# Moving the one-hot ramp and edge weights from SBUF to PSUM, and merging paired transpose banks and their semaphores in both layers

A Trainium2 kernel in raw Bass, reviewed for correctness before it was run.

## The reference

~~~python
import numpy as np
import jax
import jax.numpy as jnp
def _softmax(x, axis=-1):
    return jax.nn.softmax(x, axis=axis)
def _gelu(x):
    return jax.nn.gelu(x, approximate=True)
def _silu(x):
    return jax.nn.silu(x)
def _sigmoid(x):
    return jax.nn.sigmoid(x)
def _layernorm(x, axis=-1, eps=1e-05):
    m = jnp.mean(x, axis=axis, keepdims=True)
    v = jnp.var(x, axis=axis, keepdims=True)
    return (x - m) / jnp.sqrt(v + eps)
def _scatter_add(tgt, idx, src, axis=0):
    return tgt.at[idx].add(src)
def _segment_sum(src, seg, n):
    return jax.ops.segment_sum(src, seg, n)
kernel_name = 'mk_gnn_resnorm_d2_gnn_r8_e57a64'
def setup_inputs(seed: int=0):
    np.random.seed(seed)
    _w = jnp.asarray
    def _rec_inputs():
        import jax
        import jax.numpy as jnp
        _gk = jax.random.key(seed)
        x = -0.0005121 + 1.001 * jax.random.normal(jax.random.fold_in(_gk, 1), (12500, 64), jnp.float32)
        src = jax.random.randint(jax.random.fold_in(_gk, 2), (400000,), 0, 12500, jnp.int32)
        dst = jax.random.randint(jax.random.fold_in(_gk, 3), (400000,), 0, 12500, jnp.int32)
        _o = jnp.argsort(dst, stable=True)
        src = src[_o]
        dst = dst[_o]
        return (x, src, dst)
    x, src, dst = _rec_inputs()
    def _L0_gnn_setup():
        import jax, jax.numpy as jnp
        import numpy as np
        N_NODES = 6250
        NEG_SLOPE = 0.01
        key = jax.random.key(seed)
        ks = jax.random.split(key, 5)
        N, E, D = (N_NODES, 100000, 64)
        x = jax.random.normal(ks[0], (N, D), dtype=jnp.float32)
        edge_index = jax.random.randint(ks[1], (2, E), 0, N, dtype=jnp.int64)
        W1 = jax.random.normal(ks[2], (2 * D, D), dtype=jnp.float32) * (1.0 / np.sqrt(2 * D))
        b1 = jnp.zeros((D,), dtype=jnp.float32)
        W2 = jax.random.normal(ks[3], (D, D), dtype=jnp.float32) * (1.0 / np.sqrt(D))
        b2 = jnp.zeros((D,), dtype=jnp.float32)
        return {'x': x, 'edge_index': edge_index, 'W1': W1, 'b1': b1, 'W2': W2, 'b2': b2}
    _L0_gnn_all = _L0_gnn_setup()
    _L0_gnn_in = {k: v for k, v in _L0_gnn_all.items() if k in ('W1', 'b1', 'W2', 'b2')}
    del _L0_gnn_all
    def _L1_gnn_setup():
        import jax, jax.numpy as jnp
        import numpy as np
        DIM = 64
        HEADS = 4
        N_NODES = 6250
        N_EDGES = 100000
        NEG_SLOPE = 0.2
        key = jax.random.key(seed)
        k1, k2, k3, k4, k5 = jax.random.split(key, 5)
        meta_x = jax.random.normal(k1, (N_NODES, DIM), dtype=jnp.float32)
        meta_edge_index = jax.random.randint(k2, (2, N_EDGES), 0, N_NODES, dtype=jnp.int64)
        glorot = float(np.sqrt(2.0 / (DIM + HEADS * DIM)))
        W = jax.random.normal(k3, (DIM, HEADS * DIM), dtype=jnp.float32) * glorot
        att_src = jax.random.normal(k4, (1, HEADS, DIM), dtype=jnp.float32) * glorot
        att_dst = jax.random.normal(k5, (1, HEADS, DIM), dtype=jnp.float32) * glorot
        bias = jnp.zeros((DIM,), dtype=jnp.float32)
        return {'meta_x': meta_x, 'meta_edge_index': meta_edge_index, 'W': W, 'att_src': att_src, 'att_dst': att_dst, 'bias': bias}
    _L1_gnn_all = _L1_gnn_setup()
    _L1_gnn_in = {k: v for k, v in _L1_gnn_all.items() if k in ('W', 'att_src', 'att_dst', 'bias')}
    del _L1_gnn_all
    return {'x': x, 'src': src, 'dst': dst, 'L0_gnn_W1': _L0_gnn_in['W1'], 'L0_gnn_b1': _L0_gnn_in['b1'], 'L0_gnn_W2': _L0_gnn_in['W2'], 'L0_gnn_b2': _L0_gnn_in['b2'], 'L1_gnn_W': _L1_gnn_in['W'], 'L1_gnn_att_src': _L1_gnn_in['att_src'], 'L1_gnn_att_dst': _L1_gnn_in['att_dst'], 'L1_gnn_bias': _L1_gnn_in['bias']}
def reference(x, src, dst, L0_gnn_W1, L0_gnn_b1, L0_gnn_W2, L0_gnn_b2, L1_gnn_W, L1_gnn_att_src, L1_gnn_att_dst, L1_gnn_bias):
    import jax
    import jax.numpy as jnp
    def _L0_gnn_ref(x, edge_index, W1, b1, W2, b2):
        import jax, jax.numpy as jnp
        import numpy as np
        N_NODES = 6250
        NEG_SLOPE = 0.01
        src = edge_index[0]
        dst = edge_index[1]
        x_i = x[dst]
        x_j = x[src]
        msg_in = jnp.concatenate([x_i, x_j - x_i], axis=-1)
        h = jax.nn.leaky_relu(msg_in @ W1 + b1, NEG_SLOPE)
        h = jax.nn.leaky_relu(h @ W2 + b2, NEG_SLOPE)
        out = jax.ops.segment_sum(h, dst, num_segments=x.shape[0])
        return out
    def _L1_gnn_ref(meta_x, meta_edge_index, W, att_src, att_dst, bias):
        import jax, jax.numpy as jnp
        import numpy as np
        DIM = 64
        HEADS = 4
        N_NODES = 6250
        N_EDGES = 100000
        NEG_SLOPE = 0.2
        N = meta_x.shape[0]
        loops = jnp.arange(N, dtype=meta_edge_index.dtype)
        edge = jnp.concatenate([meta_edge_index, jnp.stack([loops, loops])], axis=1)
        src, dst = (edge[0], edge[1])
        x = (meta_x @ W).reshape(N, HEADS, DIM)
        a_src = jnp.sum(x * att_src, axis=-1)
        a_dst = jnp.sum(x * att_dst, axis=-1)
        logits = a_src[src] + a_dst[dst]
        logits = jax.nn.leaky_relu(logits, NEG_SLOPE)
        seg_max = jax.ops.segment_max(logits, dst, num_segments=N)
        ex = jnp.exp(logits - seg_max[dst])
        seg_sum = jax.ops.segment_sum(ex, dst, num_segments=N)
        alpha = ex / (seg_sum[dst] + 1e-16)
        msg = x[src] * alpha[:, :, None]
        out = jax.ops.segment_sum(msg, dst, num_segments=N)
        return out.mean(axis=1) + bias
    edge_index = jnp.stack([src, dst])
    x = _layernorm(x + _L0_gnn_ref(x, edge_index, L0_gnn_W1, L0_gnn_b1, L0_gnn_W2, L0_gnn_b2), axis=-1)
    x = _layernorm(x + _L1_gnn_ref(x, edge_index, L1_gnn_W, L1_gnn_att_src, L1_gnn_att_dst, L1_gnn_bias), axis=-1)
    return x
_drawn_inputs = setup_inputs
def setup_inputs(seed=0):
    import zlib
    import numpy as np
    out = dict(_drawn_inputs(seed))
    spreads = {'L0_gnn_b1': (0.0, 0.1), 'L0_gnn_b2': (0.0, 0.1), 'L1_gnn_bias': (0.0, 0.1)}
    factors = {'L1_gnn_att_src': 4.224, 'L1_gnn_att_dst': 8.0}
    for name, (base, spread) in spreads.items():
        noise = np.random.default_rng([zlib.crc32(name.encode()), seed]).standard_normal(out[name].shape)
        drawn = base * np.exp(spread * noise) if base else spread * noise
        out[name] = jnp.asarray(drawn.astype(out[name].dtype))
    for name, factor in factors.items():
        out[name] = (out[name] * factor).astype(out[name].dtype)
    return out
~~~

## The kernel before

This version passed the check below.

Parts that the change does not touch are left out, as marked.

~~~python
import concourse.bass as bass
from concourse import mybir
from contextlib import ExitStack
N, E, D, H = 12500, 400000, 64, 4
P = 128
NB = -(-N // P)
LAST = N - (NB - 1) * P
TG = 8
GE = TG * P
GS = 8
TS = TG * GS
NT = E // P
NG = -(-E // GE)
NS = -(-NG // GS)
G = NS * GS
T = G * TG
EP = T * P
XW = D + 1 + H
UW = H * (D + 1)
YW = UW + H + 1
BIG = 2.0 ** 100
STEPS = G + NB - 1
PAST = GS + 3
AHEAD = PAST - 1
BF = 3 * D
PADNODE = 1000000
NC = -(-NT // P)
RL = NT - (NC - 1) * P
NU = -(-NC // 4)
NCH = 7
BC = NB // NCH
LN_OPS = 7
EPS = 1e-5
def build(nc, x, src, dst, W1, b1, W2, b2, W, att_src, att_dst, bias, out, q_dram, x_dram, srcT_dram,
          dstT_dram, dst_dram):
    f32, i32, bf16 = mybir.dt.float32, mybir.dt.int32, mybir.dt.bfloat16
    ALU, ACT, AX = mybir.AluOpType, mybir.ActivationFunctionType, mybir.AxisListType
    ds = bass.ds
    ctx = ExitStack()
    with ctx:
        def sb(name, shape, dt=f32):
            return ctx.enter_context(nc.sbuf_tensor(name, shape, dt))
        def sem(name):
            return ctx.enter_context(nc.semaphore(name))
# ... lines 45 to 47 left out
        S = sb("S", [P, 4 * TG, P], bf16)
        ST = sb("ST", [P, TG, P], bf16)
        Y = sb("Y", [P, TG, YW])
# ... lines 51 to 57 left out
        edgeM = sb("edgeM", [P, 2 * TS, H])
        edgeE = sb("edgeE", [P, 2 * TS, H + 1])
        edgeA = sb("edgeA", [P, TG, 32])
        ident = sb("ident", [P, P])
        identb = sb("identb", [P, P], bf16)
        iotaf = rowX[:, 0:P]
        iota = sb("iota", [P, P], bf16)
        blk = sb("blk", [P, NB])
        Bt = sb("Bt", [1, AHEAD + G + 1], i32)
        rel = sb("rel", [P, TG], bf16)
        adst = sb("adst", [P, NB, H])
        adp = sb("adp", [P, NB, 3, H], bf16)
        Mx = sb("Mx", [P, NB, H])
        adx = sb("adx", [P, TG, H])
        zz = sb("zz", [P, 2, TG, H])
        lz = sb("lz", [P, 2, TG, H])
        dw = sb("dw", [P, TG, H])
        wb = sb("wb", [P, TG, H])
        nz = sb("nz", [P, 3, H])
        mnew = sb("mnew", [P, H])
        warm = sb("warm", [P, 2])
        breath = sb("breath", [P, 8])
        dd = sb("dd", [P, 2, H])
        ee = sb("ee", [P, 2, H])
# ... lines 82 to 99 left out
        Yf = Y[:, :, :].rearrange("p t d -> p (t d)")
        b2r = Yf[0:1, 0:2 * TG * D].rearrange("p (a c) -> p a c", a=2)
        b2p = Yf[0:1, 2 * TG * D:2 * TG * D + 3 * TG * D // 2].bitcast(bf16).rearrange("p (k c) -> p k c", k=3)
        pu = ctx.enter_context(nc.psum_tensor("pu", [P, 2 * 512], f32))
        ps = [ctx.enter_context(nc.psum_tensor(f"ps{i}", [P, 512], f32)) for i in range(6)]
        ps += [pu[:, 0:512], pu[:, 512:1024]]
        x0 = state[:, 0:NB * D].rearrange("p (b d) -> p b d", d=D)
        pq = state[:, NB * D:4 * NB * D].bitcast(bf16).rearrange("p (b k c) -> p b k c", k=3, c=2 * D)
        acc = state[:, :].rearrange("p (b h d) -> p b h d", h=H, d=D + 1)
        g0 = big[:, 0:TS * BF].bitcast(bf16).rearrange("p (t k d) -> p t k d", k=3, d=D)
        g0r = big[:, 0:TS * BF].bitcast(bf16).rearrange("p (t d) -> p t d", d=BF)
        g1 = big[:, 0:2 * TS * XW].rearrange("p (t d) -> p t d", d=XW)
        h1 = Yf[:, 0:TG * D].rearrange("p (t d) -> p t d", d=D)
        az1 = Yf[:, TG * D:2 * TG * D].rearrange("p (t d) -> p t d", d=D)
        az2 = Yf[:, 2 * TG * D:3 * TG * D]
        h2 = Yf[:, 3 * TG * D:4 * TG * D]
        h2p = rowX[:, 0:3 * TG * D // 2].bitcast(bf16).rearrange("p (k c) -> p k c", k=3)
        h1T = rowA[:, 0:4 * P].rearrange("p (t e) -> p t e", e=P)
        Sf = S[:, 2 * TG:4 * TG, :].rearrange("p t n -> p (t n)").bitcast(f32).rearrange("p (t n) -> p t n", n=P)
        rows_i = big[:, 0:NC * P].bitcast(i32)
# ... lines 120 to 128 left out
        gath = [[sem(f"gath{l}{p}") for p in range(2)] for l in range(2)]
        row_in = sem("row_in")
        fredge_flatd = sem("fredge_flatd")
        gdone = sem("gdone")
        rested = sem("rested")
        LAGS = [{"rel": 0, "S": 0, "stp0": 0, "stp1": 0, "sts0": 0, "sts1": 0, "z0": 0, "z1": 0, "az0": 0,
                 "az1": 0, "h0": 1, "h1": 1, "htp0": 1, "htp1": 1, "hts0": 1, "hts1": 1, "z2": 1, "az2": 1,
                 "h2": 2, "hi": 2, "rest": 2, "mid": 2, "lo": 3, "U": 3, "us": 4, "acc": 4},
                {"rel": 0, "S": 0, "stp0": 0, "stp1": 0, "sts0": 0, "sts1": 0, "ad": 0, "adx": 1, "zz": 1,
                 "lz": 1, "dw": 1, "w": 1, "sf0": 1, "sf1": 2, "y0": 2, "y1": 2, "U0": 2, "U1": 2, "nz": 3,
                 "nl": 3, "np": 3, "mnew": 3, "dd": 3, "e": 3, "mb": 3, "tm": 3, "old": 3, "acc": 4}]
        L = [{n: sem(f"l{l}_{n}") for n in LAGS[l]} for l in range(2)]
        class Turn:
            def __init__(self, eng, l, sn, r=0, b=0, tail=-1):
                self.eng, self.l, self.sn, self.r, self.b, self.tail = eng, l, sn, r, b, tail
                self.values = {}
            def has(self, lag):
                return lag > self.tail
            def after(self, stage, back):
                if back not in self.values:
                    value = self.sn + (PAST + 1 - back)
                    self.values[back] = value if isinstance(value, int) else self.eng.snap(value)
                self.eng.wait_ge(L[self.l][stage], self.values[back])
# ... lines 152 to 163 left out
        def tails(eng, l, turn):
            for k in range(4):
                turn(Turn(eng, l, STEPS + k, tail=k))
        def prime(eng, l, names):
            for n in names.split():
                eng.sem_inc(L[l][n], PAST - LAGS[l][n])
# ... lines 170 to 265 left out
        def _(pool):
            nc.gpsimd.iota(iotaf[:, :], [[1, P]], base=0, channel_multiplier=0,
                           allow_small_or_imprecise_dtypes=True).then_inc(s["cst"], 1)
            nc.gpsimd.iota(blk[:, :], [[P, NB]], base=0, channel_multiplier=0,
                           allow_small_or_imprecise_dtypes=True).then_inc(s["cst"], 1)
            nc.gpsimd.memset(ident[:, :], 0.0).then_inc(s["idn"], 1)
            pool.wait_ge(s["idn"], 1)
            nc.gpsimd.affine_select(out=ident[:, :], in_=ident[:, :], compare_op=ALU.not_equal, fill=1.0,
                                    base=0, pattern=[[-1, P]], channel_multiplier=1).then_inc(s["idn"], 1)
            pool.sem_inc(rested, 8)
            for l in range(2):
# ... lines 277 to 282 left out
                def gathers(i, q, half):
# ... lines 284 to 289 left out
                    for r in range(GS):
                        pool.wait_ge(L[l]["y1" if l else "z1"], free)
                        apart(pool)
                        for t in range(r * TG, r * TG + TG):
# ... lines 294 to 307 left out
        def _(dve):
# ... lines 309 to 343 left out
            link(v.tensor_copy(b2r[:, 1, :].rearrange("p (t d) -> p t d", d=D),
                               b2r[:, 0:1, 0:D].to_broadcast([1, TG, D])))
            link(v.tensor_copy(b2p[:, 0, :], b2r[:, 1, :]))
            link(v.tensor_tensor(b2r[:, 1, :], b2r[:, 1, :], b2p[:, 0, :], ALU.subtract))
# ... lines 348 to 354 left out
                    dve.wait_ge(t["m"], k + 1)
                    receive(k)
                dve.wait_ge(t["m"], NB // 2)
                receive(NB // 2 - 1)
            dve.wait_ge(s["cst"], 2)
            dve.wait_ge(s["idn"], 2)
            link(v.tensor_copy(iota[:, :], iotaf[:, :]))
            v.tensor_copy(identb[:, :], ident[:, :]).then_inc(s["idb"], 1)
            def give0(k):
                v.tensor_copy(st2[:, :, 0:D], x0[:, ds(k * 2, 2), :]).then_inc(tab0["st"], 1)
            def receive0(k):
                pv = ps[5][:, 0:4 * D].rearrange("p (b c) -> p b c", b=2)
                def part(n):
# ... lines 368 to 377 left out
                return ap[:, h * 4:(h + 1) * 4, :]
            def onehot(k, half, buf):
                k.after("S", 1)
                v.tensor_scalar(rel[:, :], dstc[:, half, ds(k.r * TG, TG)], blk[:, ds(k.b, 1)], None,
                                ALU.subtract).then_inc(L[k.l]["rel"], 1)
                k.after("rel", 0)
                v.tensor_tensor(S[:, ds(buf, TG), :], iota[:, :].unsqueeze(1).to_broadcast([P, TG, P]),
                                rel[:, :].unsqueeze(2).to_broadcast([P, TG, P]),
                                ALU.is_equal).then_inc(L[k.l]["S"], 1)
            blocks = Past(dve, "block", 4, NB - 1)
            def turn0(half):
                m = L[0]
                def turn(k):
# ... lines 391 to 395 left out
                    if k.has(3):
                        k.after("mid", 3)
                        v.tensor_tensor(h2p[:, 2, :], h2, h2p[:, 1, :], ALU.subtract).then_inc(m["lo"], 1)
                    if k.has(0):
                        onehot(k, half, (k.sn % 4) * TG)
                    elif k.has(3):
                        k.after("lo", 3)
                    if k.has(4):
                        b = blocks.back(4 - max(k.tail, 0))
                        k.after("us", 4)
                        v.tensor_tensor(x0[:, ds(b, 1), :], x0[:, ds(b, 1), :], usum[:, :].unsqueeze(1),
                                        ALU.add).then_inc(m["acc"], 1)
                    if k.has(1):
                        for h in range(2):
                            k.after(f"az{h}", 1)
                            v.tensor_tensor(hv(h1, h), ps[4 + h][:, 0:256].rearrange("p (t d) -> p t d", d=D),
                                            hv(az1, h), ALU.max).then_inc(m[f"h{h}"], 1)
                    if k.has(2):
                        k.after("az2", 2)
                        v.tensor_tensor(h2, ps[7][:, :], az2, ALU.max).then_inc(m["h2"], 1)
                        k.after("hi", 2)
                        v.tensor_tensor(h2, h2, h2p[:, 0, :], ALU.subtract).then_inc(m["rest"], 1)
                    if k.has(0):
# ... lines 419 to 421 left out
            def steps0(i, q, half):
                dve.wait_ge(dst_in[half], (q + 1) * 16)
                steps(dve, 0, i, first0, turn0(half))
                dve.sem_inc(fredge_flatd, 1)
            prime(dve, 0, "rel S h0 h1 h2 rest lo us acc")
            dve.sem_inc(fredge_flatd, 2)
            for n in (2, 3, 4, 5, 6, 7):
                link(v.memset(ps[n][:, :], 0.0))
            link(v.memset(rowX[:, :], 0.0))
            dve.wait_ge(s["b2in"], 16)
            link(v.memset(Y[:, :, :], 0.0))
            dve.sem_inc(clean, 1)
            supers(dve, steps0)
# ... lines 435 to 437 left out
            def norm(first, y, o):
                base = first
                with dve.Fori(0, NCH) as c:
# ... lines 441 to 449 left out
                    lk(v.tensor_scalar(mm, mm, 1.0 / D, None, ALU.mult))
                    lk(v.tensor_tensor(yy, yy, mm.unsqueeze(2).to_broadcast([P, BC, D]), ALU.subtract))
                    lk(v.tensor_tensor(ln_t, yy, yy, ALU.mult))
                    lk(v.tensor_reduce(vv, ln_t, AX.X, ALU.add))
# ... lines 454 to 456 left out
                    lk(v.reciprocal(vv, vv))
                    lk(v.tensor_tensor(o(c), yy, vv.unsqueeze(2).to_broadcast([P, BC, D]), ALU.mult))
            norm(0, lambda c: x0[:, ds(c * BC, BC), :], lambda c: x1[:, ds(c * BC, BC), 0:D])
            def give1(k):
# ... lines 461 to 470 left out
            link(v.tensor_tensor(adp[:, :, 2, :], Mx[:, :, :], adp[:, :, 1, :], ALU.subtract))
            link(v.tensor_tensor(Mx[:, :, :], x1[:, :, D + 1:XW], adst[:, :, :], ALU.add))
            link(v.scalar_tensor_tensor(Mx[:, :, :], Mx[:, :, :], 0.2, Mx[:, :, :], ALU.mult, ALU.max))
            for h in range(H):
                link(v.tensor_copy(acc[:, :, h, :], x1[:, :, 0:D + 1]))
            link(v.memset(S[:, :, :], 0.0))
            link(v.memset(rowR[:, 0:1], -BIG))
            link(v.memset(rowR[:, GE:GE + 1], -BIG))
            link(v.memset(ps[2][:, :], 0.0))
            link(v.memset(ps[6][:, :], 0.0))
            link(v.memset(ps[7][:, :], 0.0))
            link(v.memset(Y[:, :, :], 0.0))
            link(v.memset(mnew[:, :], 0.0))
            link(v.memset(warm[:, :], 0.0))
            link(v.memset(wb[:, :, :], 0.0))
            link(v.memset(Tm[:, :, :], 0.0))
            prime(dve, 1, "rel S adx zz lz dw y0 y1 nz nl np mnew dd old acc")
            dve.sem_inc(clean, 1)
            def maxima(i, q, half):
# ... lines 490 to 495 left out
                for h in range(H):
                    a = v.tensor_copy(edgeA[:, :, h * GS:(h + 1) * GS], gt[:, :, h, :])
                a.then_inc(sgv, 1)
                dve.wait_ge(row_in, i * (16 * H) + 16 * H)
# ... lines 500 to 502 left out
                for h in range(2):
                    lk(3 + h, v.tensor_tensor_scan(rowF[:, h * 512:h * 512 + 512],
                                                   rowR[:, h * 512:h * 512 + 512], ps[3 + h][0:32, :],
                                                   -BIG if h == 0 else rowF[:, 511:512], ALU.add, ALU.max))
                rowM = rowD[:, :].bitcast(f32)
                v.tensor_tensor_scan(rowM[:, ::-1], rowR[:, 1:GE + 1][:, ::-1], rowF[:, ::-1],
                                     -BIG, ALU.add, ALU.max).then_inc(sgv, 1)
                dve.wait_ge(sgv, i * 4 + 3)
                v.tensor_scalar(rowF[0:GS, :], rowR[0:GS, 1:GE + 1], -1.0, None, ALU.is_lt).then_inc(sgv, 1)
                dve.wait_ge(sgp, i * 2 + 2)
                own = ds(half * TS, TS)
                pm = ps[5][:, 0:TG * 32].rearrange("p (j h g) -> p j h g", j=TG, h=H)
                for h in range(H):
                    a = v.tensor_copy(edgeM[:, own, h].rearrange("p (g j) -> p j g", j=TG), pm[:, :, h, :])
                lk(5, a)
                fl = ps[5][:, 256:256 + TG * GS].rearrange("p (j g) -> p j g", j=TG)
                lk(6, v.tensor_copy(edgeE[:, own, H].rearrange("p (g j) -> p j g", j=TG), fl))
                lk(7, v.tensor_tensor(edgeE[:, own, 0:H], edgeM[:, own, :],
                                      edgeE[:, own, H:H + 1].to_broadcast([P, TS, H]), ALU.mult))
                lk(8, v.tensor_scalar(edgeE[:, own, H].rearrange("p (g j) -> p j g", j=TG), fl, BIG, None,
                                      ALU.mult))
                dve.sem_inc(sgv, 1)
            tiles = Past(dve, "tile", 2, 2 * TS - TG)
            blocks1 = Past(dve, "blk", 4, NB - 1)
            def weigh(k, h, at):
                k.after(f"U{h}", 3)
                rows = slice(h * 4, h * 4 + 4)
                v.tensor_tensor(Y[:, rows, 0:UW].rearrange("p t (h d) -> p t h d", h=H),
                                g1[:, ds(at + h * 4, 4), 0:D + 1].unsqueeze(2).to_broadcast([P, 4, H, D + 1]),
                                wb[:, rows, :].unsqueeze(3).to_broadcast([P, 4, H, D + 1]),
                                ALU.mult).then_inc(L[1][f"y{h}"], 1)
            def turn1(half):
                m = L[1]
                def turn(k):
# ... lines 537 to 541 left out
                    if k.has(4):
                        ab = acc[:, ds(blocks1.back(4 - t), 1), :, :].rearrange("p b h d -> p (b h) d")
                        k.after("old", 4)
                        k.after("tm", 4)
                        v.tensor_tensor(ab, ab, Tm[:, :, :], ALU.add).then_inc(m["acc"], 1)
                    if k.has(1):
                        here = tiles.back(1)
                        zf = zz[:, :, :, :].rearrange("p a t h -> p (a t h)")
                        k.after("ad", 1)
                        v.tensor_reduce(adx[:, :, :],
                                        ps[2][:, 0:TG * 3 * H].rearrange("p (t k h) -> p t h k", k=3, h=H),
                                        AX.X, ALU.add).then_inc(m["adx"], 1)
                    if k.has(3):
                        b = blocks1.back(3 - t)
                        mb = Mx[:, ds(b, 1), :]
                        ends = pu[:, ds(((k.sn + 1) % 2) * 512, YW)]
                        k.after("U1", 3)
                        v.tensor_tensor(nz[:, 0:1, :], ends[:, UW:UW + H].unsqueeze(1), adst[:, ds(b, 1), :],
                                        ALU.add).then_inc(m["nz"], 1)
                    if k.has(1):
                        k.after("adx", 1)
                        v.tensor_tensor(zz[:, 0], g1[:, ds(here, TG), D + 1:XW], adx[:, :, :], ALU.add)
                        v.tensor_tensor(zz[:, 1], edgeM[:, ds(here, TG), :], adx[:, :, :], ALU.add
                                        ).then_inc(m["zz"], 1)
                    if k.has(3):
                        k.after("nz", 3)
# ... lines 568 to 628 left out
        def _(pe):
# ... lines 630 to 643 left out
            with pe.Fori(0, NB // 2) as k:
                pe.wait_ge(tab0["st"], k + 1)
                for j in range(2):
                    last = t_.transpose(ps[4][0:D + 1, j * P:j * P + P], st2[:, j, :], ident[:, :])
                last.then_inc(tab0["tp"], 1)
                pe.wait_ge(tab0["tc"], k + 1)
                pe.wait_ge(tab0["v"], k + 1)
                for j in range(2):
                    last = t_.matmul(ps[5][:, j * 2 * D:(j + 1) * 2 * D], stT[:, j, :], w1[:, :],
                                     start=True, stop=True)
                last.then_inc(tab0["m"], 1)
            pe.wait_ge(s["bt"], 2)
            def transposes(k, buf):
                k.after("S", 0)
                hot = S[:, ds(buf, TG), :]
                for h in range(2):
                    k.after(f"sts{h}", 1)
                    o = ps[h][:, 0:2 * P].bitcast(bf16)
                    for t in range(4):
                        last = t_.transpose(o[:, t * P:t * P + P], hot[:, h * 4 + t, :], identb[:, :])
                    last.then_inc(L[k.l][f"stp{h}"], 1)
            def turn0(half):
                m = L[0]
                def turn(k):
                    if k.has(3):
                        buf = ((k.sn + 1) % 4) * TG
                        hot = S[:, ds(buf, TG), :]
                        k.after("lo", 3)
                        k.after("us", 4)
                        for t in range(TG):
                            last = t_.matmul(ps[6][:, 0:BF].rearrange("p (k d) -> p k d", k=3), hot[:, t, :],
                                             h2p[:, :, t * D:t * D + D], start=(t == 0), stop=(t == TG - 1))
                        last.then_inc(m["U"], 1)
                    if k.has(0):
                        transposes(k, (k.sn % 4) * TG)
                    if k.has(1):
                        for h in range(2):
                            k.after(f"h{h}", 1)
                            k.after(f"hts{h}", 2)
                            for j in range(2):
                                last = t_.transpose(ps[2 + h][:, j * P:j * P + P],
                                                    h1[:, h * 4 + 2 * j:h * 4 + 2 * j + 2, :]
                                                    .rearrange("p t d -> p (t d)"), ident[:, :])
                            last.then_inc(m[f"htp{h}"], 1)
                    if k.has(0):
                        for h in range(2):
                            k.after(f"sts{h}", 0)
                            for j in range(3):
                                t_.matmul(ps[4 + h][:, 0:256], identb[:, :],
                                          g0[:, ds(k.r * TG + (half * TS + 4 * h), 4), j, :], start=(j == 0),
                                          stop=False, skip_group_check=True)
                            for t in range(4):
                                for j in range(3):
                                    last = t_.matmul(ps[4 + h][:, t * D:t * D + D], ST[:, h * 4 + t, :],
                                                     pq[:, ds(k.b, 1), j, 0:D], start=False,
                                                     stop=(t == 3 and j == 2), skip_group_check=True)
                            last.then_inc(m[f"z{h}"], 1)
                    if k.has(1):
                        k.after("h2", 2)
                        t_.matmul(ps[7][:, :], onesb[:, :], b2q[:, :], start=True, stop=False,
                                  skip_group_check=True)
                        for j in range(4):
                            if j % 2 == 0:
                                k.after(f"hts{j // 2}", 1)
                            last = t_.matmul(ps[7][:, j * P:j * P + P], h1T[:, j, :], w2d[:, :], start=False,
                                             stop=(j == 3), skip_group_check=True)
                        last.then_inc(m["z2"], 1)
                return turn
            first0 = first_block(pe, "pe_first0")
            def steps0(i, q, half):
                pe.wait_ge(gath[0][half], q * (16 * TS) + 16 * TS)
                pe.sem_inc(gdone, 1)
                steps(pe, 0, i, first0, turn0(half))
            pe.wait_ge(s["b2in"], 16)
            pe.wait_ge(s["idb"], 1)
            prime(pe, 0, "stp0 stp1 htp0 htp1 z0 z1 U z2")
            pe.sem_inc(gdone, 2)
            pe.wait_ge(clean, 1)
            supers(pe, steps0)
            tails(pe, 0, turn0(0))
            with pe.Fori(0, NB // 2) as k:
                pe.wait_ge(tab1["st"], k + 1)
                apart(pe)
                for j in range(2):
                    last = t_.transpose(ps[4][0:D, j * P:j * P + P], st2[:, j, 0:D], ident[:, :])
                last.then_inc(tab1["tp"], 1)
                pe.wait_ge(tab1["tc"], k + 1)
                pe.wait_ge(tab1["v"], k * 2 + 1)
                for j in range(2):
                    last = t_.matmul(ps[5][:, j * 2 * H:(j + 1) * 2 * H], stT[0:D, j, :], va[:, :], start=True, stop=True)
                last.then_inc(tab1["m"], 1)
            def turns(i):
                pe.wait_ge(sgv, i * 4 + 2)
                apart(pe)
                for j in range(TG):
                    last = t_.transpose(ps[3 + j // 4][0:32, (j % 4) * P:(j % 4) * P + P], edgeA[:, j, :], ident[:, :])
                last.then_inc(sgp, 1)
                rowM = rowD[:, :].bitcast(f32)
                pe.wait_ge(sgv, i * 4 + 4)
                apart(pe)
                for j in range(TG):
                    t_.transpose(ps[5][:, j * 32:j * 32 + 32], rowM[:, j * P:(j + 1) * P], ident[0:32, 0:32])
                for j in range(TG):
                    last = t_.transpose(ps[5][:, 256 + j * GS:256 + j * GS + GS],
                                        rowF[0:GS, j * P:(j + 1) * P], ident[0:GS, 0:GS])
                last.then_inc(sgp, 1)
            def sums(k, h):
                k.after(f"sf{h}", 2)
                k.after(f"y{h}", 2)
                bank = pu[:, ds((k.sn % 2) * 512, YW)]
                for t in range(h * 4, h * 4 + 4):
                    last = t_.matmul(bank, Sf[:, t, :], Y[:, t, :], start=(t == 0),
                                     stop=(t == 7))
                last.then_inc(L[1][f"U{h}"], 1)
            def turn(k):
                if k.has(2):
                    k.after("tm", 4)
                    sums(k, 0)
                if k.has(0):
                    transposes(k, (k.sn % 2) * TG)
                if k.has(2):
                    sums(k, 1)
                if k.has(0):
                    dests = adp[:, ds(k.b, 1), :, :].rearrange("p b k h -> p (b k h)")
                    k.after("adx", 1)
                    for h in range(2):
                        k.after(f"sts{h}", 0)
                        for t in range(h * 4, h * 4 + 4):
                            last = t_.matmul(ps[2][:, t * 3 * H:(t + 1) * 3 * H], ST[:, t, :], dests,
                                             start=True, stop=True)
                    last.then_inc(L[1]["ad"], 1)
            first1 = first_block(pe, "pe_first1")
            def steps1(i, q, half):
                turns(i)
                steps(pe, 1, i, first1, turn)
            prime(pe, 1, "stp0 stp1 ad U0 U1")
            pe.wait_ge(clean, 2)
            supers(pe, steps1)
            tails(pe, 1, turn)
            pe.wait_ge(s["wf"], 16 * (H + 1))
            with pe.Fori(0, NB // 2) as k:
                pe.wait_ge(fin["st"], k + 1)
                for j in range(2):
                    for u in range(2):
                        last = t_.transpose(ps[4][:, (j * 2 + u) * P:(j * 2 + u + 1) * P],
                                            Y[:, j, u * P:u * P + P], ident[:, :])
                last.then_inc(fin["tp"], 1)
                pe.wait_ge(fin["tc"], k + 1)
                pe.wait_ge(fin["v"], k + 1)
                for j in range(2):
                    o = ps[6][:, j * D:j * D + D]
                    t_.matmul(o, Sf[:, j * 2, :], wf[:, 0, :], start=True, stop=False)
                    t_.matmul(o, Sf[:, j * 2 + 1, :], wf[:, 1, :], start=False, stop=False)
                    last = t_.matmul(o, ones[:, :], biasr[:, :], start=False, stop=True)
                last.then_inc(fin["m"], 1)
        @block.scalar
        def _(act):
            a_ = nc.scalar
            with nc.allow_non_contiguous_dma(reason="one destination per group"):
                act.dma_start(Bt[0:1, AHEAD:AHEAD + NG], dst.rearrange("(g e) -> g e", e=64)[0::GE // 64, 0:1]
                              .rearrange("g e -> e g")).then_inc(s["b_ld"], 16)
            for k, a in enumerate((src, dst)):
                if k:
                    act.wait_ge(s["rf"], 1)
                act.dma_start(rows_i[:, 0:(NC - 1) * P].rearrange("p (c e) -> p c e", e=P),
                              a[0:(NC - 1) * P * P].rearrange("(c p e) -> p c e", p=P, e=P)
                              ).then_inc(s["rows_in"], 16)
                act.dma_start(rows_i[0:RL, (NC - 1) * P:NC * P],
                              a[(NC - 1) * P * P:E].rearrange("(p e) -> p e", e=P)).then_inc(s["rows_in"], 16)
            for k, table in enumerate((srcT, dstT)):
                for q in range(NU):
                    act.wait_ge(s["rt"], k * NU + q + 1)
                    n = min(4 * P, NT - q * 4 * P)
                    a_.copy(table[:, q * 4 * P:q * 4 * P + n], ps[(k * NU + q) % 2][:, 0:n]).then_inc(s["rc"], 1)
            def copied(m, rows):
                with act.Fori(0, NB // 2) as k:
                    act.wait_ge(m["tp"], k + 1)
                    a_.copy(stT[0:rows, :, :], ps[4][0:rows, 0:2 * P].rearrange("p (a b) -> p a b", a=2)
                            ).then_inc(m["tc"], 1)
            copied(tab0, D + 1)
            act.wait_ge(s["bt"], 2)
            def to_sbuf(k):
                for h in range(2):
                    k.after(f"stp{h}", 0)
                    a_.copy(ST[:, h * 4:h * 4 + 4, :],
                            ps[h][:, 0:2 * P].bitcast(bf16).rearrange("p (t n) -> p t n", t=4)
                            ).then_inc(L[k.l][f"sts{h}"], 1)
            def turn0(k):
                m = L[0]
                if k.has(0):
                    to_sbuf(k)
                if k.has(2):
                    k.after("U", 3)
                    k.after("h2", 2)
                    a_.copy(h2p[:, 0, :], h2).then_inc(m["hi"], 1)
                if k.has(1):
                    for h in range(2):
                        k.after(f"htp{h}", 1)
                        a_.copy(h1T[:, h * 2:h * 2 + 2, :], ps[2 + h][:, 0:2 * P].rearrange("p (t n) -> p t n", t=2)
                                ).then_inc(m[f"hts{h}"], 1)
                if k.has(2):
                    k.after("rest", 2)
                    a_.copy(h2p[:, 1, :], h2).then_inc(m["mid"], 1)
                if k.has(0):
                    for h in range(2):
                        k.after(f"z{h}", 0)
                        a_.mul(az1[:, h * 4:h * 4 + 4, :],
                               ps[4 + h][:, 0:256].rearrange("p (t d) -> p t d", d=D), 0.01
                               ).then_inc(m[f"az{h}"], 1)
                if k.has(1):
                    k.after("z2", 1)
                    a_.mul(az2, ps[7][:, :], 0.01).then_inc(m["az2"], 1)
            first0 = first_block(act, "act_first0")
            def steps0(i, q, half):
                steps(act, 0, i, first0, turn0)
            prime(act, 0, "sts0 sts1 hts0 hts1 az0 az1 az2 hi mid")
            act.wait_ge(clean, 1)
            supers(act, steps0)
            tails(act, 0, turn0)
            def roots(base):
                with act.Fori(0, NCH) as c:
                    act.wait_ge(lna, c * 2 + (base * 2 * NCH + 1))
                    vv = var[:, ds(c * BC, BC)]
                    a_.activation(vv, vv, ACT.Sqrt).then_inc(lna, 1)
            roots(0)
            copied(tab1, D)
            act_tiles = Past(act, "act_tile", 2, 2 * TS - TG)
            act_blocks = Past(act, "act_block", 3, NB - 1)
            def ends(k, h, back):
                k.after(f"U{h}", back + 1)
                at = act_tiles.back(back - max(k.tail, 0))
                a_.copy(Y[:, h * 4:h * 4 + 4, UW:YW], edgeE[:, ds(at + h * 4, 4), :])
                a_.copy(Sf[:, h * 4:h * 4 + 4, :], S[:, ds(((k.sn + back) % 2) * TG + 4 * h, 4), :]
                        ).then_inc(L[1][f"sf{h}"], 1)
            def turn1(half):
                m = L[1]
                def turn(k):
                    if k.has(2):
                        ends(k, 1, 2)
                    if k.has(3):
                        k.after("dd", 3)
                        a_.activation(ee[:, :, :], dd[:, :, :], ACT.Exp).then_inc(m["e"], 1)
                        b = act_blocks.back(3 - max(k.tail, 0))
                        a_.copy(Mx[:, ds(b, 1), :], mnew[:, :].unsqueeze(1)).then_inc(m["mb"], 1)
                    if k.has(3):
                        k.after("e", 3)
                        for h in range(H):
                            a = a_.activation(Tm[:, h, :], pu[:, ds(((k.sn + 1) % 2) * 512 + h * (D + 1), D + 1)],
                                              ACT.Copy, scale=ee[:, 1, h:h + 1])
                        a.then_inc(m["tm"], 1)
                    if k.has(1):
                        ends(k, 0, 1)
                    if k.has(0):
                        to_sbuf(k)
                    if k.has(1):
                        k.after("y1", 2)
                        a_.activation(wb[:, :, :], dw[:, :, :], ACT.Exp).then_inc(m["w"], 1)
                    if k.has(0):
                        act_tiles.push(k.r * TG + half * TS)
                        act_blocks.push(k.b)
                return turn
            first1 = first_block(act, "act_first1")
            def steps1(i, q, half):
                a_.activation(warm[:, 1:2], warm[:, 0:1], ACT.Exp)
                steps(act, 1, i, first1, turn1(half))
            prime(act, 1, "sts0 sts1 w sf0 sf1 e mb tm")
            act.wait_ge(clean, 2)
            act.wait_ge(sgv, 5)
            supers(act, steps1)
            tails(act, 1, turn1(0))
            with act.Fori(0, NB // 2) as k:
                act.wait_ge(fin["tp"], k + 1)
                a_.copy(Sf[:, 0:4, :], ps[4][:, :].rearrange("p (t n) -> p t n", t=4)).then_inc(fin["tc"], 1)
            roots(1)
_IN = ["x", "src", "dst", "L0_gnn_W1", "L0_gnn_b1", "L0_gnn_W2", "L0_gnn_b2", "L1_gnn_W", "L1_gnn_att_src",
       "L1_gnn_att_dst", "L1_gnn_bias"]
def kernel(**inputs):
# ... lines 921 to 927 left out
    for name in _IN:
        a = _np.ascontiguousarray(inputs[name])
        arrays["in_" + name] = a
        args.append(nc.dram_tensor("in_" + name, a.shape, _mybir.dt.from_np(a.dtype), kind="ExternalInput").ap())
    args.append(nc.dram_tensor("out_0", (N, D), f32, kind="ExternalOutput").ap())
    for name, shape, dt in (("q_dram", (NB * P, BF), _mybir.dt.bfloat16), ("x_dram", (NB * P, XW), f32),
                            ("srcT_dram", (P, T), i32), ("dstT_dram", (P, T), f32), ("dst_dram", (EP,), i32)):
        args.append(nc.dram_tensor(name, shape, dt, kind="Internal").ap())
# ... lines 936 to 939 left out
~~~

## The change

The one-hot comparison and the message weighting each read two SBUF operands on the Vector engine. The change puts the column ramp (`iotas`) and the softmax weights (`wb`) into PSUM banks, so each instruction reads one operand from PSUM. To free those banks, layer 0 packs its four `h1` transposes into `ps[2]`, layer 1 packs its eight one-hot transposes into `ps[0]`, and the per-super edge transposes share `ps[3]`. The paired semaphores become single `htp`/`hts` and `stp`/`sts`, with one Scalar copy per group in place of two.

~~~diff
--- before.py
+++ after.py
@@ -60,9 +60,8 @@
         edgeA = sb("edgeA", [P, TG, 32])
         ident = sb("ident", [P, P])
         identb = sb("identb", [P, P], bf16)
         iotaf = rowX[:, 0:P]
-        iota = sb("iota", [P, P], bf16)
         blk = sb("blk", [P, NB])
         Bt = sb("Bt", [1, AHEAD + G + 1], i32)
         rel = sb("rel", [P, TG], bf16)
         adst = sb("adst", [P, NB, H])
@@ -71,9 +70,8 @@
         adx = sb("adx", [P, TG, H])
         zz = sb("zz", [P, 2, TG, H])
         lz = sb("lz", [P, 2, TG, H])
         dw = sb("dw", [P, TG, H])
-        wb = sb("wb", [P, TG, H])
         nz = sb("nz", [P, 3, H])
         mnew = sb("mnew", [P, H])
         warm = sb("warm", [P, 2])
         breath = sb("breath", [P, 8])
@@ -102,8 +100,10 @@
         b2p = Yf[0:1, 2 * TG * D:2 * TG * D + 3 * TG * D // 2].bitcast(bf16).rearrange("p (k c) -> p k c", k=3)
         pu = ctx.enter_context(nc.psum_tensor("pu", [P, 2 * 512], f32))
         ps = [ctx.enter_context(nc.psum_tensor(f"ps{i}", [P, 512], f32)) for i in range(6)]
         ps += [pu[:, 0:512], pu[:, 512:1024]]
+        iotas = [ps[3][:, 0:P], ps[5][:, 0:P]]
+        wb = ps[1][:, 0:TG * H].rearrange("p (t h) -> p t h", h=H)
         x0 = state[:, 0:NB * D].rearrange("p (b d) -> p b d", d=D)
         pq = state[:, NB * D:4 * NB * D].bitcast(bf16).rearrange("p (b k c) -> p b k c", k=3, c=2 * D)
         acc = state[:, :].rearrange("p (b h d) -> p b h d", h=H, d=D + 1)
         g0 = big[:, 0:TS * BF].bitcast(bf16).rearrange("p (t k d) -> p t k d", k=3, d=D)
@@ -131,11 +131,11 @@
         fredge_flatd = sem("fredge_flatd")
         gdone = sem("gdone")
         rested = sem("rested")
         LAGS = [{"rel": 0, "S": 0, "stp0": 0, "stp1": 0, "sts0": 0, "sts1": 0, "z0": 0, "z1": 0, "az0": 0,
-                 "az1": 0, "h0": 1, "h1": 1, "htp0": 1, "htp1": 1, "hts0": 1, "hts1": 1, "z2": 1, "az2": 1,
+                 "az1": 0, "h0": 1, "h1": 1, "htp": 1, "hts": 1, "z2": 1, "az2": 1,
                  "h2": 2, "hi": 2, "rest": 2, "mid": 2, "lo": 3, "U": 3, "us": 4, "acc": 4},
-                {"rel": 0, "S": 0, "stp0": 0, "stp1": 0, "sts0": 0, "sts1": 0, "ad": 0, "adx": 1, "zz": 1,
+                {"rel": 0, "S": 0, "stp": 0, "sts": 0, "ad": 0, "adx": 1, "zz": 1,
                  "lz": 1, "dw": 1, "w": 1, "sf0": 1, "sf1": 2, "y0": 2, "y1": 2, "U0": 2, "U1": 2, "nz": 3,
                  "nl": 3, "np": 3, "mnew": 3, "dd": 3, "e": 3, "mb": 3, "tm": 3, "old": 3, "acc": 4}]
         L = [{n: sem(f"l{l}_{n}") for n in LAGS[l]} for l in range(2)]
         class Turn:
@@ -357,9 +357,9 @@
                 dve.wait_ge(t["m"], NB // 2)
                 receive(NB // 2 - 1)
             dve.wait_ge(s["cst"], 2)
             dve.wait_ge(s["idn"], 2)
-            link(v.tensor_copy(iota[:, :], iotaf[:, :]))
+            link(v.tensor_copy(iotas[0][:, :], iotaf[:, :]))
             v.tensor_copy(identb[:, :], ident[:, :]).then_inc(s["idb"], 1)
             def give0(k):
                 v.tensor_copy(st2[:, :, 0:D], x0[:, ds(k * 2, 2), :]).then_inc(tab0["st"], 1)
             def receive0(k):
@@ -380,9 +380,9 @@
                 k.after("S", 1)
                 v.tensor_scalar(rel[:, :], dstc[:, half, ds(k.r * TG, TG)], blk[:, ds(k.b, 1)], None,
                                 ALU.subtract).then_inc(L[k.l]["rel"], 1)
                 k.after("rel", 0)
-                v.tensor_tensor(S[:, ds(buf, TG), :], iota[:, :].unsqueeze(1).to_broadcast([P, TG, P]),
+                v.tensor_tensor(S[:, ds(buf, TG), :], iotas[k.l][:, :].unsqueeze(1).to_broadcast([P, TG, P]),
                                 rel[:, :].unsqueeze(2).to_broadcast([P, TG, P]),
                                 ALU.is_equal).then_inc(L[k.l]["S"], 1)
             blocks = Past(dve, "block", 4, NB - 1)
             def turn0(half):
@@ -424,9 +424,9 @@
                 steps(dve, 0, i, first0, turn0(half))
                 dve.sem_inc(fredge_flatd, 1)
             prime(dve, 0, "rel S h0 h1 h2 rest lo us acc")
             dve.sem_inc(fredge_flatd, 2)
-            for n in (2, 3, 4, 5, 6, 7):
+            for n in (2, 4, 5, 6, 7):
                 link(v.memset(ps[n][:, :], 0.0))
             link(v.memset(rowX[:, :], 0.0))
             dve.wait_ge(s["b2in"], 16)
             link(v.memset(Y[:, :, :], 0.0))
@@ -473,8 +473,9 @@
             link(v.scalar_tensor_tensor(Mx[:, :, :], Mx[:, :, :], 0.2, Mx[:, :, :], ALU.mult, ALU.max))
             for h in range(H):
                 link(v.tensor_copy(acc[:, :, h, :], x1[:, :, 0:D + 1]))
             link(v.memset(S[:, :, :], 0.0))
+            link(v.tensor_copy(iotas[1][:, :], iotas[0][:, :]))
             link(v.memset(rowR[:, 0:1], -BIG))
             link(v.memset(rowR[:, GE:GE + 1], -BIG))
             link(v.memset(ps[2][:, :], 0.0))
             link(v.memset(ps[6][:, :], 0.0))
@@ -510,13 +511,13 @@
                 dve.wait_ge(sgv, i * 4 + 3)
                 v.tensor_scalar(rowF[0:GS, :], rowR[0:GS, 1:GE + 1], -1.0, None, ALU.is_lt).then_inc(sgv, 1)
                 dve.wait_ge(sgp, i * 2 + 2)
                 own = ds(half * TS, TS)
-                pm = ps[5][:, 0:TG * 32].rearrange("p (j h g) -> p j h g", j=TG, h=H)
+                pm = ps[3][:, 0:TG * 32].rearrange("p (j h g) -> p j h g", j=TG, h=H)
                 for h in range(H):
                     a = v.tensor_copy(edgeM[:, own, h].rearrange("p (g j) -> p j g", j=TG), pm[:, :, h, :])
                 lk(5, a)
-                fl = ps[5][:, 256:256 + TG * GS].rearrange("p (j g) -> p j g", j=TG)
+                fl = ps[3][:, 256:256 + TG * GS].rearrange("p (j g) -> p j g", j=TG)
                 lk(6, v.tensor_copy(edgeE[:, own, H].rearrange("p (g j) -> p j g", j=TG), fl))
                 lk(7, v.tensor_tensor(edgeE[:, own, 0:H], edgeM[:, own, :],
                                       edgeE[:, own, H:H + 1].to_broadcast([P, TS, H]), ALU.mult))
                 lk(8, v.tensor_scalar(edgeE[:, own, H].rearrange("p (g j) -> p j g", j=TG), fl, BIG, None,
@@ -676,16 +677,16 @@
                         last.then_inc(m["U"], 1)
                     if k.has(0):
                         transposes(k, (k.sn % 4) * TG)
                     if k.has(1):
+                        k.after("hts", 2)
                         for h in range(2):
                             k.after(f"h{h}", 1)
-                            k.after(f"hts{h}", 2)
                             for j in range(2):
-                                last = t_.transpose(ps[2 + h][:, j * P:j * P + P],
+                                last = t_.transpose(ps[2][:, (h * 2 + j) * P:(h * 2 + j) * P + P],
                                                     h1[:, h * 4 + 2 * j:h * 4 + 2 * j + 2, :]
                                                     .rearrange("p t d -> p (t d)"), ident[:, :])
-                            last.then_inc(m[f"htp{h}"], 1)
+                        last.then_inc(m["htp"], 1)
                     if k.has(0):
                         for h in range(2):
                             k.after(f"sts{h}", 0)
                             for j in range(3):
@@ -701,11 +702,10 @@
                     if k.has(1):
                         k.after("h2", 2)
                         t_.matmul(ps[7][:, :], onesb[:, :], b2q[:, :], start=True, stop=False,
                                   skip_group_check=True)
+                        k.after("hts", 1)
                         for j in range(4):
-                            if j % 2 == 0:
-                                k.after(f"hts{j // 2}", 1)
                             last = t_.matmul(ps[7][:, j * P:j * P + P], h1T[:, j, :], w2d[:, :], start=False,
                                              stop=(j == 3), skip_group_check=True)
                         last.then_inc(m["z2"], 1)
                 return turn
@@ -715,9 +715,9 @@
                 pe.sem_inc(gdone, 1)
                 steps(pe, 0, i, first0, turn0(half))
             pe.wait_ge(s["b2in"], 16)
             pe.wait_ge(s["idb"], 1)
-            prime(pe, 0, "stp0 stp1 htp0 htp1 z0 z1 U z2")
+            prime(pe, 0, "stp0 stp1 htp z0 z1 U z2")
             pe.sem_inc(gdone, 2)
             pe.wait_ge(clean, 1)
             supers(pe, steps0)
             tails(pe, 0, turn0(0))
@@ -741,11 +741,11 @@
                 rowM = rowD[:, :].bitcast(f32)
                 pe.wait_ge(sgv, i * 4 + 4)
                 apart(pe)
                 for j in range(TG):
-                    t_.transpose(ps[5][:, j * 32:j * 32 + 32], rowM[:, j * P:(j + 1) * P], ident[0:32, 0:32])
+                    t_.transpose(ps[3][:, j * 32:j * 32 + 32], rowM[:, j * P:(j + 1) * P], ident[0:32, 0:32])
                 for j in range(TG):
-                    last = t_.transpose(ps[5][:, 256 + j * GS:256 + j * GS + GS],
+                    last = t_.transpose(ps[3][:, 256 + j * GS:256 + j * GS + GS],
                                         rowF[0:GS, j * P:(j + 1) * P], ident[0:GS, 0:GS])
                 last.then_inc(sgp, 1)
             def sums(k, h):
                 k.after(f"sf{h}", 2)
@@ -759,25 +759,30 @@
                 if k.has(2):
                     k.after("tm", 4)
                     sums(k, 0)
                 if k.has(0):
-                    transposes(k, (k.sn % 2) * TG)
+                    k.after("S", 0)
+                    k.after("sts", 1)
+                    o = ps[0][:, :].bitcast(bf16)
+                    hot = S[:, ds((k.sn % 2) * TG, TG), :]
+                    for t in range(TG):
+                        last = t_.transpose(o[:, t * P:t * P + P], hot[:, t, :], identb[:, :])
+                    last.then_inc(L[1]["stp"], 1)
                 if k.has(2):
                     sums(k, 1)
                 if k.has(0):
                     dests = adp[:, ds(k.b, 1), :, :].rearrange("p b k h -> p (b k h)")
                     k.after("adx", 1)
-                    for h in range(2):
-                        k.after(f"sts{h}", 0)
-                        for t in range(h * 4, h * 4 + 4):
-                            last = t_.matmul(ps[2][:, t * 3 * H:(t + 1) * 3 * H], ST[:, t, :], dests,
-                                             start=True, stop=True)
+                    k.after("sts", 0)
+                    for t in range(TG):
+                        last = t_.matmul(ps[2][:, t * 3 * H:(t + 1) * 3 * H], ST[:, t, :], dests,
+                                         start=True, stop=True)
                     last.then_inc(L[1]["ad"], 1)
             first1 = first_block(pe, "pe_first1")
             def steps1(i, q, half):
                 turns(i)
                 steps(pe, 1, i, first1, turn)
-            prime(pe, 1, "stp0 stp1 ad U0 U1")
+            prime(pe, 1, "stp ad U0 U1")
             pe.wait_ge(clean, 2)
             supers(pe, steps1)
             tails(pe, 1, turn)
             pe.wait_ge(s["wf"], 16 * (H + 1))
@@ -836,12 +841,10 @@
                     k.after("U", 3)
                     k.after("h2", 2)
                     a_.copy(h2p[:, 0, :], h2).then_inc(m["hi"], 1)
                 if k.has(1):
-                    for h in range(2):
-                        k.after(f"htp{h}", 1)
-                        a_.copy(h1T[:, h * 2:h * 2 + 2, :], ps[2 + h][:, 0:2 * P].rearrange("p (t n) -> p t n", t=2)
-                                ).then_inc(m[f"hts{h}"], 1)
+                    k.after("htp", 1)
+                    a_.copy(h1T[:, :, :], ps[2][:, :].rearrange("p (t n) -> p t n", t=4)).then_inc(m["hts"], 1)
                 if k.has(2):
                     k.after("rest", 2)
                     a_.copy(h2p[:, 1, :], h2).then_inc(m["mid"], 1)
                 if k.has(0):
@@ -855,9 +858,9 @@
                     a_.mul(az2, ps[7][:, :], 0.01).then_inc(m["az2"], 1)
             first0 = first_block(act, "act_first0")
             def steps0(i, q, half):
                 steps(act, 0, i, first0, turn0)
-            prime(act, 0, "sts0 sts1 hts0 hts1 az0 az1 az2 hi mid")
+            prime(act, 0, "sts0 sts1 hts az0 az1 az2 hi mid")
             act.wait_ge(clean, 1)
             supers(act, steps0)
             tails(act, 0, turn0)
             def roots(base):
@@ -893,9 +896,11 @@
                         a.then_inc(m["tm"], 1)
                     if k.has(1):
                         ends(k, 0, 1)
                     if k.has(0):
-                        to_sbuf(k)
+                        k.after("stp", 0)
+                        a_.copy(ST[:, :, :], ps[0][:, :].bitcast(bf16).rearrange("p (t n) -> p t n", t=TG)
+                                ).then_inc(m["sts"], 1)
                     if k.has(1):
                         k.after("y1", 2)
                         a_.activation(wb[:, :, :], dw[:, :, :], ACT.Exp).then_inc(m["w"], 1)
                     if k.has(0):
@@ -905,9 +910,9 @@
             first1 = first_block(act, "act_first1")
             def steps1(i, q, half):
                 a_.activation(warm[:, 1:2], warm[:, 0:1], ACT.Exp)
                 steps(act, 1, i, first1, turn1(half))
-            prime(act, 1, "sts0 sts1 w sf0 sf1 e mb tm")
+            prime(act, 1, "sts w sf0 sf1 e mb tm")
             act.wait_ge(clean, 2)
             act.wait_ge(sgv, 5)
             supers(act, steps1)
             tails(act, 1, turn1(0))
~~~

## The check

The check is the build for the chip, then a run in the instruction-level simulator with its race detector on. The run must end, and the outputs must be finite and agree with the reference within bounds. The ways it can end:

A. it passes
B. a data race: two accesses to the same memory (SBUF, PSUM or DRAM) that nothing orders, a PSUM bank conflict among them
C. a semaphore race: a wait that different increments can meet, or an increment or clear that is not ordered with a wait and can change what the wait sees
D. deadlock or hang: instructions wait on each other for ever, whether the build finds the cycle, the simulator stops, or the run times out
E. NaN or inf turns up in an output or on the way
F. wrong values: finite, but they differ from the reference by more than the check allows
G. a read of memory that was never written or still holds another tile's data, or an access out of bounds
H. the build refuses the kernel: no space, an operand or instruction that the hardware rules do not allow, or a check of the builder such as low-precision accumulation
I. the chip stops the program with an error

## The review, before the run

`k.after(stage, back)` waits for the stage to finish group `sn - back`. The target is `sn + PAST + 1 - back`, against a prime of `PAST - lag` plus one increment per trip. Each changed place is checked against that rule.

**Ramp in `ps[3]`, layer 0.** It is written once under `link`. `ps[3]` leaves the memset list, so it is not cleared. The old writer, `ps[2 + h]`, now goes to `ps[2]` only. The first table uses `ps[4]` and `ps[5]`, the index transposes `ps[0]` and `ps[1]`, `z` uses `ps[4 + h]`, `U` uses `ps[6]` and `z2` uses `ps[7]`. No visible code touches `ps[3]` before layer 1, and the second table also stays in `ps[4]` and `ps[5]`.

**Ramp in `ps[5]`, layer 1.** `iotas[1]` is copied after the second table has been received and before `dve.sem_inc(clean, 1)`. PE waits `clean` ≥ 2 before its edge transposes overwrite `ps[3]`. The edge result that used `ps[5]` moved to `ps[3]` on both the PE and DVE sides.

**Edge transposes sharing `ps[3]`.** This place deserves the least trust.
- The first batch writes `ps[3]` and `ps[4]`, partitions 0:32, and the two scans read them.
- The second batch writes `ps[3]` columns 0:256 and 256:320. It waits `sgv` ≥ `i * 4 + 4`, which the `is_lt` instruction posts after both scans and the reverse scan.
- DVE reads `pm` and `fl` after `sgp` ≥ `i * 2 + 2`.
- The next first batch waits `(i + 1) * 4 + 2`, posted by the next `edgeA` copy. That copy follows `lk(5)` to `lk(8)` in DVE order.
- Every reuse is therefore ordered. All 320 columns read are written on 128 partitions.

**`wb` in `ps[1]`.** ACT writes it after `k.after("y1", 2)`, and DVE reads it in `weigh` under the unchanged `w` ordering. PE no longer uses `ps[1]` in layer 1. The initial memset follows layer 0's last `sts1`→`z1`→`az1`→`h1` chain. No unordered pair shares the bank.

**`ps[0]`, `stp`/`sts`.** Eight bf16 transposes of 128 columns make 1024 × 2 B, exactly one 2 KiB bank. PE waits `sts` of group `sn-1` before writing, and ACT waits `stp` of group `sn`. Overwriting `ST` is safe because `ad` of `sn-1` precedes these transposes on PE. The stages keep their places in each engine's order, so no new wait cycle appears.

**`ps[2]`, `htp`/`hts`.** Four fp32 transposes fill 512 columns. PE waits `hts` of `sn-2` before the first. `htp` is posted once, after both halves, and one ACT copy reads all 512. `z2` waits `hts` of `sn-1`. The next `h1` write waits `az`, which ACT issues after `hts`, so the source is not overwritten early.

**Primes and names.** `htp`, `hts`, `stp` and `sts` are each in `LAGS` and primed once by the engine that increments them. `transposes` and `to_sbuf`, which use the paired names, are now called only in layer 0. In tails `has(0)` is false, so `stp` and `sts` are not waited on. A stale name in an omitted line would stop the build; none is visible.

**Operand rules.** The Trainium skill's PSUM page allows a Vector instruction one PSUM tensor input. `onehot` pairs the PSUM ramp with SBUF `rel`, and `weigh` pairs SBUF `g1` with PSUM `wb`. The same page wants 4-byte engine writes to PSUM; both tensors are fp32. GpSimd still writes `iotaf` in SBUF. Mixed fp32 and bf16 inputs already appear in the `h2`/`h2p` subtraction.

**Numerics and unwritten reads.** Ramp values 0 to 127 are exact in either dtype, and an out-of-block `rel` still cannot round into that range. `ps[2]` is cleared in full, `wb` is cleared, and `ps[0]` is written before its first read.

Chances: A 82%, B 6%, C 1%, D 3%, E 1%, F 2%, G 1%, H 4%, I 0%.
Forecast: A.

## The result

The version passed the check.

## An earlier try

An earlier version of this change gave wrong values:

~~~text
output 0 (12500, 64): relative error 1.358e+00 (under 2e-2 is asked for); farthest at (12186, 24): -3.2390520572662354 for 4.579538822174072
~~~

From that version to this one:

~~~diff
--- before.py
+++ after.py
@@ -352,18 +352,19 @@
                 with dve.Fori(0, NB // 2 - 1) as k:
                     dve.wait_ge(t["tp"], k + 1)
                     give(k + 1)
                     dve.wait_ge(t["m"], k + 1)
                     receive(k)
                 dve.wait_ge(t["m"], NB // 2)
                 receive(NB // 2 - 1)
             dve.wait_ge(s["cst"], 2)
             dve.wait_ge(s["idn"], 2)
+            link(v.tensor_copy(iotas[0][:, :], iotaf[:, :]))
             v.tensor_copy(identb[:, :], ident[:, :]).then_inc(s["idb"], 1)
             def give0(k):
                 v.tensor_copy(st2[:, :, 0:D], x0[:, ds(k * 2, 2), :]).then_inc(tab0["st"], 1)
             def receive0(k):
                 pv = ps[5][:, 0:4 * D].rearrange("p (b c) -> p b c", b=2)
                 def part(n):
                     return pq[:, ds(k * 2, 2), n, :]
                 def split(n, ins):
                     ins.then_inc(spl, 1)
@@ -420,19 +421,18 @@
             first0 = first_block(dve, "first0")
             def steps0(i, q, half):
                 dve.wait_ge(dst_in[half], (q + 1) * 16)
                 steps(dve, 0, i, first0, turn0(half))
                 dve.sem_inc(fredge_flatd, 1)
             prime(dve, 0, "rel S h0 h1 h2 rest lo us acc")
             dve.sem_inc(fredge_flatd, 2)
             for n in (2, 4, 5, 6, 7):
                 link(v.memset(ps[n][:, :], 0.0))
-            link(v.tensor_copy(iotas[0][:, :], iotaf[:, :]))
             link(v.memset(rowX[:, :], 0.0))
             dve.wait_ge(s["b2in"], 16)
             link(v.memset(Y[:, :, :], 0.0))
             dve.sem_inc(clean, 1)
             supers(dve, steps0)
             tails(dve, 0, turn0(0))
             dve.wait_ge(L[0]["acc"], STEPS + PAST)
             link(v.memset(x1[:, :, D:D + 1], 1.0))
             def norm(first, y, o):
~~~

## Why

The earlier try decides the most delicate place, the source of the ramp. Its failing version and the passing one differ only in where `link(v.tensor_copy(iotas[0][:, :], iotaf[:, :]))` stands. In the failing one it came after the first table and the PSUM memsets. In the passing one it stands right after the waits on `cst` and `idn`, where the old copy into the SBUF `iota` stood.

`iotaf` is a view, `rowX[:, 0:P]`, in a buffer used for other things: `h2p` lies in the same bytes, and `link(v.memset(rowX[:, :], 0.0))` clears it later. A later copy gives `ps[3]` fewer chances to be spoiled, so the destination does not explain the failure. The likely cause is that the first 128 columns of `rowX` no longer held 0 to 127 at the later place. The result was finite and wrong by 1.358. That fits wrong one-hots in both layers, because `iotas[1]` is copied from `iotas[0]`. In the lines shown, neither the writes to `h2p` nor that memset runs before the later copy, so neither is the culprit. Which instruction overwrote `rowX` is not shown.

**The ramp's life in `ps[3]`.** The early copy must survive through the layer-0 loop, until the copy into `iotas[1]`. The memset list is now `(2, 4, 5, 6, 7)`. With bank 3 left in it, the ramp would have become zeros before the first `onehot` (not run). Both tables use `ps[4]` and `ps[5]`. The `h1` transposes moved from `ps[2 + h]` to `ps[2]`; left in place, the second half would have overwritten the ramp (not run).

**The handover to `ps[5]`.** `iotas[1]` is copied on DVE before the second `dve.sem_inc(clean, 1)`. PE passes `pe.wait_ge(clean, 2)` before its first edge transposes into `ps[3]`. The second batch of edge transposes now writes `ps[3]`, and `pm` and `fl` read it there. Had the transposes stayed in `ps[5]`, they would have destroyed the layer-1 ramp (not run).

**Two batches in `ps[3]`.** The second batch waits for `sgv` at `i * 4 + 4`, posted after the scans that read the first. DVE then waits for `sgp` at `i * 2 + 2`. The next first batch waits for `sgv` at `(i + 1) * 4 + 2`, which DVE posts only in the next super.

**`wb` in `ps[1]`.** ACT writes it after `k.after("y1", 2)`, so the previous group's weighing has finished. The layer-1 one-hot transposes now use only `ps[0]`. Left in two banks, they would have written over `wb` in columns 0 to 31 (not run).

**Merged semaphores.** `htp`, `hts`, `stp` and `sts` each get one increment per trip, and each is primed once by its own engine. `last.then_inc(m["htp"], 1)` moved out of the `h` loop. Left inside, it would have posted twice per trip and released ACT too soon (not run). Eight bf16 transposes of 128 columns fill 2048 bytes, one whole bank. Four fp32 ones fill 512 words, also one bank.

**Numerics.** The ramp is now fp32 beside a bf16 `rel`. The values 0 to 127 are exact in both, and the pass covers the mixed comparison.

The evidence does not settle what `link` does inside, the omitted layer-1 waits on `w`, or whether the change saves time.

## On a chip

The Trainium skill's PSUM page says that two engines touching one bank and quadrant at once raise a collision error and can return wrong data. ACT's writes of `wb` and DVE's reads of it in `ps[1]` therefore rest on the `w` and `y1` waits holding on the chip as they did in the simulator. No chip run or timing is shown.

## The review in hindsight

The forecast was right. The deciding steps were the bank-by-bank account of `ps[3]`, `ps[5]`, `ps[1]` and `ps[0]`, and the check of each merged semaphore's wait distance against its trips.

There is a real flaw in the ramp paragraph. "It is written once under `link`" checks that the destination stays untouched, but never asks whether the source is still intact when the copy runs. The declaration `iotaf = rowX[:, 0:P]` shows that the source is borrowed scratch. The earlier try failed with the same banks and the same copy, placed later. The review could have closed this in one line: the copy stands where the version before already read `iotaf` with success.

It also named the sharing of `ps[3]` by the edge transposes as the place to trust least. The shown failure was at the ramp copy.

## What to carry to other kernels

When a constant moves to another memory, check the source as well as the destination: if it is a view of scratch, find where it is still valid. A copy that passes at one place can give finite wrong values at a later one, with no race reported. When a bank becomes a long-lived home, go through every memset list, transpose target and reader that used that bank before.
